# A change to a kernel

A Trainium2 kernel in Tile. Each change is traced through the code before it is run; then its result is given, and at the end why.

## The inputs

From the reference program:

~~~python
kernel_name = 'mk_conv_attn_hybrid_d4_conv_nhwc96_4543e3'
~~~

The reference program's inputs, by name, type and shape:

~~~text
x: float32 [4, 64, 64, 96]
L0_conv_in_proj_w: float32 [384, 96]
L0_conv_conv_w: float32 [192, 1, 3, 3]
L0_conv_conv_b: float32 [192]
L0_conv_x_proj_w: float32 [4, 38, 192]
L0_conv_dt_w: float32 [4, 192, 6]
L0_conv_dt_b: float32 [4, 192]
L0_conv_A_logs: float32 [768, 16]
L0_conv_Ds: float32 [768]
L0_conv_ln_w: float32 [192]
L0_conv_ln_b: float32 [192]
L0_conv_out_proj_w: float32 [96, 192]
L1_conv_in_proj_w: float32 [384, 96]
L1_conv_conv_w: float32 [192, 1, 3, 3]
L1_conv_conv_b: float32 [192]
L1_conv_x_proj_weight: float32 [4, 38, 192]
L1_conv_dt_projs_weight: float32 [4, 192, 6]
L1_conv_dt_projs_bias: float32 [4, 192]
L1_conv_A_logs: float32 [768, 16]
L1_conv_Ds: float32 [768]
L1_conv_ln_gamma: float32 [192]
L1_conv_ln_beta: float32 [192]
L1_conv_out_proj_w: float32 [96, 192]
L2_attn_Wqkv: float32 [96, 288]
L2_attn_bqkv: float32 [288]
L2_attn_Wff: float32 [96, 96]
L2_attn_bff: float32 [96]
L2_ffn_W1: float32 [384, 96]
L2_ffn_b1: float32 [384]
L2_ffn_W2: float32 [96, 384]
L2_ffn_b2: float32 [96]
L3_attn_Wqkv: float32 [96, 288]
L3_attn_bqkv: float32 [288]
L3_attn_Wff: float32 [96, 96]
L3_attn_bff: float32 [96]
L3_ffn_W1: float32 [384, 96]
L3_ffn_b1: float32 [384]
L3_ffn_W2: float32 [96, 384]
L3_ffn_b2: float32 [96]
~~~

## The kernel

This version passes the check below. Parts that the changes do not touch are left out, as marked.

~~~python
from contextlib import ExitStack
import concourse.bass as bass
import concourse.tile as tile
from concourse import mybir
from concourse.masks import make_identity
from concourse._compat import with_exitstack
F32 = mybir.dt.float32
F16 = mybir.dt.float16
BF16 = mybir.dt.bfloat16
F8 = mybir.dt.float8e5
AF = mybir.ActivationFunctionType
ALU = mybir.AluOpType
C = 96
D = 192
N = 16
R = 6
K = 4
HW = 64
L = HW * HW
T = 512
NT = L // T
TB = 1024
NTB = L // TB
J = 3
NG = 2
GN = N // NG
MANUAL = {mybir.EngineType.PE, mybir.EngineType.DVE, mybir.EngineType.Activation, mybir.EngineType.Pool}
POOL_N = (1, 4, 7, 10, 13)
@with_exitstack
def kernel_body(ctx: ExitStack, tc: tile.TileContext, ins, out, layers=(0, 1, 2, 3)):
    nc = tc.nc
    NB = out.shape[0]
    wp = ctx.enter_context(tc.tile_pool(name="wp", bufs=1))
    sp = ctx.enter_context(tc.tile_pool(name="sp", bufs=1))
    ps = ctx.enter_context(tc.tile_pool(name="ps", bufs=1, space=bass.MemoryType.PSUM))
    dr = ctx.enter_context(tc.tile_pool(name="dr", bufs=1, space=bass.MemoryType.DRAM))
    def st(shape, dtype, tag, bufs, name=None):
        return sp.tile(shape, dtype, tag=tag, name=name or tag, bufs=bufs)
    def psB():
        return ps.tile([128, TB], F32, tag="psB", name="psB", bufs=2)
    def psY():
        return ps.tile([128, TB], F32, tag="psY", name="psY", bufs=1)
    def psM(shape):
        return ps.tile(shape, F32, tag="psM", name="psM", bufs=2)
    def rep(shape, name):
        return st(shape, F32, "rep", 11, name)
    def flow(shape, name, dtype=F32):
        return st(shape, dtype, "flow", 6, name)
    def part(shape, name):
        return st(shape, F32, "part", 4, name)
    def wide(shape, name):
        return st(shape, F32, "wide", 4, name)
    def thin(shape, name):
        return st(shape, F32, "thin", 3, name)
    def small(shape, name, dtype=F32):
        return st(shape, dtype, name, 2, name)
    ident = wp.tile([128, 128], F32, tag="ident", name="ident")
    make_identity(nc, ident)
    mhalf = wp.tile([128, 32], F32, tag="mhalf", name="mhalf")
    nc.vector.memset(mhalf, -0.5)
    gmat = wp.tile([C, C], F32, tag="gmat", name="gmat")
    nc.sync.dma_start(gmat, ins["c_gmat"])
    hmask = wp.tile([C, C], F32, tag="hmask", name="hmask")
    nc.sync.dma_start(hmask, ins["c_hmask"])
# ... lines 65 to 68 left out
    sel = wp.tile([96, N, 128], BF16, tag="sel", name="sel")
# ... lines 70 to 75 left out
    ident8 = wp.tile([128, 128], F8, tag="ident8", name="ident8")
    nc.vector.tensor_copy(ident8, ident, saturate=False)
    fold = wp.tile([128, 64], F32, tag="fold", name="fold")
    nc.vector.tensor_add(fold, ident[:, 0:64], ident[:, 64:128])
    minus = wp.tile([96, 2 * N], BF16, tag="minus", name="minus")
    nc.vector.tensor_scalar_mul(minus, m32[0:96], -1.0)
    def per_channel(name, cols, src, tag):
        t = wp.tile([128, J, cols], F32, tag=tag, name=tag)
        for i in range(2):
            nc.sync.dma_start(t[64 * i : 64 * i + 64], src.rearrange("(j c) k -> c j k", c=64))
        return t
    def scan_weights(li):
        p = f"L{li}_"
        a = wp.tile([128, K, J, N // 2], F32, tag=p + "a", name=p + "a")
        for h in range(2):
            for k in range(K):
                for j in range(J):
                    nc.sync.dma_start(
                        a[64 * h : 64 * h + 64, k, j],
                        ins[p + "alog"][k].rearrange("(j c) (q h) -> h j c q", c=64, h=2)[h, j],
                    )
        nc.scalar.activation(a, a, AF.Exp)
        nc.vector.tensor_scalar_mul(a, a, -1.0)
        return {"a": a, "dtb": per_channel("dtb", K, ins[p + "dtb"], p + "dtb")}
    W = {li: scan_weights(li) for li in layers if li < 2}
    def conv_weights(li):
        p = f"L{li}_"
        w = {"cb": per_channel("cb", 1, ins[p + "cb"], p + "cb")}
        wf = w["wf"] = st([C, 9, D], F32, "wf", 1)
        nc.sync.dma_start(wf, ins[p + "cw"].partition_broadcast(C))
        wx = thin([C, D], "wx")
        nc.sync.dma_start(wx, ins[p + "win"][:, 0:D])
        nc.vector.tensor_mul(wf, wf, wx.unsqueeze(1).broadcast_to([C, 9, D]))
        wz = w["wz"] = st([C, D], F32, "wz", 1)
        nc.sync.dma_start(wz, ins[p + "win"][:, D:])
        return w
    def tail_weights(li):
        p = f"L{li}_"
        lnw, lnb, ds = (per_channel(n, m, ins[p + n], p + n) for n, m in (("lnw", 1), ("lnb", 1), ("ds", K)))
        ow = st([128, J, C], F32, "w1", 1, "ow")
        dsum = small([128, J, 1], "dsum")
        dg = st([128, J, 128], F32, "dg", 1)
        for i in range(2):
            nc.sync.dma_start(ow[64 * i : 64 * i + 64], ins[p + "ow"].rearrange("(j c) o -> c j o", c=64))
        nc.vector.reduce_sum(dsum, ds, axis=mybir.AxisListType.X)
        for j in range(J):
            nc.vector.tensor_scalar_mul(dg[:, j, :], ident, dsum[:, j, :])
        return {"ow": ow, "lnw": lnw, "lnb": lnb, "dg": dg}
    def mlp_weights():
        at = [li for li in layers if li >= 2]
        n = max(len(at), 1)
        w1 = st([C, n, 4 * C], F8, "wz", 1, "w1q")
        b1f = st([128, n, 3], F32, "b1f", 1)
        held = st([128, n * (6 * C + 1) + n * 3 * C // 4], F32, "wf", 1, "pj")
        pj = held[:, 0 : n * (6 * C + 1)].rearrange("p (n c) -> p n c", n=n)
        w2 = held[:, n * (6 * C + 1) :].bitcast(F8).rearrange("p (n m c) -> p n m c", n=n, m=3)
        def quantized(q, src, shape):
            t = wide(shape, "wq")
            nc.sync.dma_start(t, src)
            yield False
            yield False
            nc.vector.tensor_copy(q, t, saturate=False)
        for a, li in enumerate(at):
            p = f"L{li}_"
            nc.sync.dma_start(pj[0:C, a, 0 : 2 * C], ins[p + "wqkv"][:, C:])
            nc.sync.dma_start(pj[C : C + 1, a, 0 : 2 * C], ins[p + "bqkv"][:, C:])
            nc.sync.dma_start(pj[0 : C + 1, a, 2 * C : 3 * C + 1], ins[p + "wqt"])
            nc.sync.dma_start(pj[0:C, a, 3 * C + 1 : 4 * C + 1], ins[p + "wff"])
            nc.sync.dma_start(pj[C : C + 1, a, 4 * C + 1 : 5 * C + 1], ins[p + "bff"])
            yield from quantized(w1[:, a], ins[p + "w1"], [C, 4 * C])
            yield from quantized(w2[:, a], ins[p + "w2"].rearrange("(m p) c -> p m c", p=128), [128, 3, C])
            b1 = small([128, 3], "b1q", F8)
            yield from quantized(b1, ins[p + "b1"], [128, 3])
            nc.vector.tensor_copy(b1f[:, a], b1)
            b2 = small([128, C], "b2q", F8)
            yield from quantized(b2, ins[p + "b2"].partition_broadcast(128), [128, C])
            nc.vector.tensor_copy(pj[:, a, 5 * C + 1 :], b2)
            W[li] = {"pj": pj[0 : C + 1, a], "w1": w1[:, a], "w2": w2[:, a], "b1f": b1f[:, a],
                     "b2f": pj[:, a, 5 * C + 1 :]}
    MORE = 2
    eps = wp.tile([128, 1], F32, tag="eps", name="eps")
    nc.vector.memset(eps, 1e-5)
    def conv_pieces(w, xin, xc, zg, done):
        norms = []
        for i in range(2):
            stats = small([C, NT, 6], "gst")
            for t in range(NT):
                xb = thin([C, T], "xb")
                nc.sync.dma_start(xb, xin[i][:, t * T : (t + 1) * T])
                if t:
                    yield False
                nc.vector.bn_stats(stats[:, t, :], xb)
            mv = small([C, 2], "gmv")
            nc.vector.bn_aggr(mv, stats)
            yield False
# ... lines 171 to 188 left out
            shift = small([C, 1], f"gshift{i}")
            nc.vector.scalar_tensor_tensor(shift, mean, -1.0, scale, ALU.mult, ALU.mult)
            norms.append((scale, shift))
        rows = T // HW
        def load(t):
            pads = []
            for i in range(2):
                r0, r1 = t * rows - 1, (t + 1) * rows + 1
                lo, hi = max(r0, 0), min(r1, HW)
                pad = wide([C, rows + 2, HW + 2], "pad")
                nc.vector.memset(pad[:, :, 0:1], 0.0)
                nc.vector.memset(pad[:, :, HW + 1 : HW + 2], 0.0)
                if lo > r0:
                    nc.vector.memset(pad[:, 0, 1 : HW + 1], 0.0)
                if hi < r1:
                    nc.vector.memset(pad[:, rows + 1, 1 : HW + 1], 0.0)
                inner = pad[:, lo - r0 : hi - r0, 1 : HW + 1]
                nc.sync.dma_start(inner, xin[i][:, lo * HW : hi * HW].rearrange("p (r c) -> p r c", c=HW))
                pads.append((pad, inner))
            return pads
        coming = load(0)
# ... lines 210 to 239 left out
                if j == J - 1:
                    done[0] += 1
                yield False
    def tail_pieces(w, units, y, xc, zg, xin, xout, tokens, wide=wide, thin=thin, psM=psM):
        U = 256
        for t in units:
            while t * U >= flushed(y):
                yield False
            tt = slice(t * U, (t + 1) * U)
            yu, xu, yt, zu = (wide([128, J, U], n) for n in ("yu", "xu", "yt", "zu"))
            yt = yt.rearrange("p j (q c) -> p (j q c)", q=2).rearrange("p (q i j c) -> p q i j c", q=2, i=2, j=J)
            yn = yu.rearrange("p j c -> p (j c)").rearrange("p (q j i c) -> p q j i c", q=2, j=J, i=2)
            nc.sync.dma_start(yu, y[:, :, tt])
            nc.sync.dma_start(xu, xc[:, :, tt])
            nc.sync.dma_start(zu, zg[:, :, tt])
            xr = st([C, 2, U], F32, "xr", 1)
            for i in range(2):
                nc.sync.dma_start(xr[:, i, :], xin[i][:, tt])
            yield False
            yield False
            tot, nmean, dev = (small([128, 4], n) for n in ("ytot", "ynm", "ydev"))
            def statistics(q, pt):
                for i in range(2):
                    c = slice(2 * q + i, 2 * q + i + 1)
                    nc.scalar.activation(
                        yt[:, q, i], pt[:, i].rearrange("p (j c) -> p j c", j=J), AF.Copy, accum_out=tot[:, c]
                    )
                c = slice(2 * q, 2 * q + 2)
                nc.scalar.activation(nmean[:, c], tot[:, c], AF.Copy, scale=-1.0 / D)
                for i in range(2):
                    c = slice(2 * q + i, 2 * q + i + 1)
                    nc.scalar.activation(
                        pt[:, i], pt[:, i], AF.Square, bias=nmean[:, c], accum_out=dev[:, c]
                    )
            for q in range(2):
                tok = slice(q * 128, (q + 1) * 128)
                pt = psM([128, 2, D])
                for j in range(J):
                    o = pt[:, :, 64 * j : 64 * j + 64]
                    nc.tensor.matmul(o, yu[:, j, tok], ident, start=True, stop=False)
                    nc.tensor.matmul(o, xu[:, j, tok], w["dg"][:, j, :], start=False, stop=True)
                if q:
                    statistics(0, pts)
                pts = pt
# ... lines 284 to 292 left out
            yield False
            def normalize(q):
                for i in range(2):
                    c = 2 * q + i
                    nc.scalar.activation(
                        yn[:, q, :, i, :], yt[:, q, i], AF.Identity, bias=nb[:, c : c + 1], scale=rstd[:, c : c + 1]
                    )
            normalize(0)
            yield False
            for q in range(2):
                tok = slice(q * 128, (q + 1) * 128)
                at = slice(t * U + q * 128, t * U + (q + 1) * 128)
                pn = psM([128, J, 128])
                for j in range(J):
                    nc.tensor.transpose(pn[:, j, :], yn[:, q, j].rearrange("p i c -> p (i c)"), ident)
                yield True
                for j in range(J):
                    nc.scalar.activation(
                        pn[:, j, :], pn[:, j, :], AF.Identity, bias=w["lnb"][:, j, :], scale=w["lnw"][:, j, :]
                    )
                yield True
                yield True
                gt = thin([128, J, 128], "gt")
                nc.vector.tensor_mul(gt, pn, zu[:, :, tok])
                if q == 0:
                    normalize(1)
                yield True
                xo = thin([128, 2, C] if tokens else [C, 2, 128], "xn")
                pos = [None, None]
                for i in range(2):
                    half = slice(64 * i, 64 * i + 64)
                    po = pos[i] = psM([128, C] if tokens else [C, 128])
                    if tokens:
                        nc.tensor.matmul(po, xr[:, i, tok], ident[0:C, 0:C], start=True, stop=False)
                    else:
                        nc.tensor.matmul(po, ident[0:C, 0:C], xr[:, i, tok], start=True, stop=False)
                    for j in range(J):
                        g, o = gt[half, j, :], w["ow"][half, j, :]
                        g, o = (g, o) if tokens else (o, g)
                        nc.tensor.matmul(po, g, o, start=False, stop=(j == J - 1))
                yield True
                for i in range(2):
                    nc.scalar.copy(xo[:, i, :], pos[i])
                    nc.sync.dma_start(xout[i][at] if tokens else xout[i][:, at], xo[:, i, :])
            if tokens:
                ready[0] = t + 1
    def pieces(li, k, t):
        if li == 0:
            if k in (0, 2):
                tt = t if k == 0 else NTB - 1 - t
                img = lambda v: v[:, tt * TB : (tt + 1) * TB]
                view = lambda v: v if k == 0 else v[:, ::-1]
                return img, [(view, lambda o: o)], lambda py, v: [
                    (py[:, s * T : (s + 1) * T], view(v)[:, s * T : (s + 1) * T]) for s in range(2)
                ]
            cols = TB // HW
            tt = t if k == 1 else NTB - 1 - t
            img = lambda v: v.rearrange("p (h w) -> p h w", w=HW)[:, :, tt * cols : (tt + 1) * cols]
            def view(v):
                v = v.rearrange("p h w -> p w h")
                return v if k == 1 else v[:, ::-1, ::-1]
            return img, [(view, lambda o: o.rearrange("p (w h) -> p w h", h=HW))], lambda py, v: [
                (py[:, s * T : (s + 1) * T], view(v)[:, s * cols // 2 : (s + 1) * cols // 2]) for s in range(2)
            ]
        img = lambda v: v[:, t * TB : (t + 1) * TB]
        if k == 0:
            return img, [(lambda v: v, lambda o: o)], None
        s = 1 << k
        n = TB // (s * HW)
        def by_row(r):
            return (
                lambda v: v.rearrange("p (a i b j) -> p i a b j", i=s, j=s, b=HW // s)[:, r],
                lambda o: o.rearrange("p (a b i j) -> p i a b j", i=s, j=s, b=HW // s)[:, r],
            )
        def by_band(a):
            return (
                lambda v: v.rearrange("p (a i b j) -> p a b i j", i=s, j=s, b=HW // s)[:, a],
                lambda o: o.rearrange("p (a b i j) -> p a b i j", i=s, j=s, b=HW // s)[:, a],
            )
        def resumed(py, v):
            v = v.rearrange("p (a i b j) -> p a b i j", i=s, j=s, b=HW // s)
            return [(py[:, a * TB // n : (a + 1) * TB // n], v[:, a]) for a in range(n)]
        return img, [by_row(r) for r in range(s)] if s < n else [by_band(a) for a in range(n)], resumed
    def imaged(li, k, v):
        return v.rearrange("p (h w) -> p h w", h=HW) if li == 0 and k in (1, 3) else v
    def prepare(ph, k, t):
        li = phases[ph][0]
        img, views, resumed = pieces(li, k, t)
# ... lines 381 to 383 left out
        raws, pps, rests, pds = [], [], [], []
        taken = {}
        def weights():
            if t == 0:
                xp = st([128, J, 76], F32, "xp", 1)
                nc.sync.dma_start(xp, ins[f"L{li}_xp"][k])
                dtw = st([76, J, 128], F32, "dtw", 1)
                nc.sync.dma_start(dtw[64:76], ins[f"L{li}_dtw"][k])
                order[0] = (xp, dtw)
        def load(j):
            if k == 0:
                xs.append(st([128, TB], F32, "xs", 3))
                nc.sync.dma_start(xs[j], img(xcd[ph][:, j, :]))
                return
            r = imaged(li, k, st([128, TB], F32, "delta", 3, "xraw"))
            nc.sync.dma_start(r, img(xcd[ph][:, j, :]))
            raws.append(r)
        def permute(j):
            xs.append(st([128, TB], F32, "xs", 3))
            for src, dst in views:
                nc.scalar.copy(dst(xs[j]), src(raws[j]))
        def project(s, j):
            if j == 0:
                pps.append(psM([76, T]))
            nc.tensor.matmul(
                pps[s], order[0][0][:, j, :], xs[j][:, halves[s]], start=(j == 0), stop=(j == J - 1)
            )
        def rows(s):
            if s == 0:
                p["parts"] = st([96, TB], BF16, "spB", 2)
                p["bc"] = dr.tile([4 * N, TB], F32, tag="bc", name="bc", bufs=2)
# ... lines 415 to 417 left out
        def cut(s, q):
            of = taken.pop(s) if q else pps[s][0 : 2 * N]
            nc.scalar.copy(p["parts"][32 * q : 32 * q + 32, halves[s]], of)
        def take(s, q):
            of = taken[s] = psM([2 * N, T])
            part = slice(0, 32 * q + 32)
            nc.tensor.matmul(of, ident[0 : 2 * N, 0 : 2 * N], rests[s][0 : 2 * N], start=True, stop=False)
            nc.tensor.matmul(of, minus[part], p["parts"][part, halves[s]], start=False, stop=True)
        def steps(s, j):
            pds.append(psM([128, T]))
            nc.tensor.matmul(
                pds[-1], order[0][1][64:76, j, :], rests[s][64:76], start=True, stop=True
            )
        def biased(s, j):
            if s == 0:
                deltas.append(st([128, TB], F32, "delta", 3))
            nc.scalar.activation(
                deltas[j][:, halves[s]], pds[J * s + j], AF.Identity, bias=W[li]["dtb"][:, j, k : k + 1]
            )
        def softplus():
            for j in range(J):
                nc.scalar.activation(deltas[j], deltas[j], AF.Softplus)
        def inputs(j):
            nc.gpsimd.tensor_mul(xs[j], deltas[j], xs[j])
        def twice(key, j, i, h):
            if i == 0 and h == 0:
                p[key][j] = [st([128, TB], F32, "dup", 12, key[:-1]) for _ in range(2)]
            of = (deltas if key == "deltas" else xs)[j]
            nc.sync.dma_start(p[key][j][i][64 * h : 64 * h + 64], of[64 * i : 64 * i + 64])
        plan = {}
        def at(place, what, *arg):
            plan.setdefault(place, []).append((what, *arg))
# ... lines 450 to 483 left out
    def spread(task):
        _, at, v, n = task
        r = reps[at, v, n] = rep([128, TB], "crep" if v else "brep")
        row = 2 * N * v + N * (n % 2) + n - n % 2
        for h in range(2):
            nc.sync.dma_start(r[64 * h : 64 * h + 64], made[at]["bc"][row + h].partition_broadcast(64))
    def begin(i):
        at, g, j, n = tiles[i]
# ... lines 492 to 499 left out
        at, g, j, n = tiles[i]
# ... lines 501 to 506 left out
    def decays(i, out):
        at, g, j, n = tiles[i]
        ph, k, t = blocks[at]
        nc.scalar.activation(
            out, made[at]["deltas"][j][n % 2], AF.Exp, scale=W[phases[ph][0]]["a"][:, k, j, n // 2 : n // 2 + 1]
        )
    def product(i):
        at, g, j, n = tiles[i]
        if n not in POOL_N:
            nc.vector.tensor_mul(scanned[i][0], scanned[i][0], made[at]["dus"][j][n % 2])
    def scan(i):
        at, g, j, n = tiles[i]
# ... lines 519 to 529 left out
    def weigh(i):
        at, g, j, n = tiles[i]
        f = scanned[i][1]
        nc.gpsimd.tensor_mul(f[:, 0:TB], f[:, 1:], reps[at, 1, n])
    def recall(i):
        at, g, j, n = tiles[i]
        ph, k, t = blocks[at]
        if k:
            sums[at, j] = imaged(phases[ph][0], k, part([128, TB], "yold"))
            nc.sync.dma_start(sums[at, j], made[at]["img"](yd[ph][:, j, :]))
    def resume(i):
        at, g, j, n = tiles[i]
        py = sums[at, g, j] = psY()
        if g == 0 and blocks[at][1] == 0:
            return
        old = sums.pop((at, j))
        if g == 0:
            parts = made[at]["resumed"](py, old)
        else:
            parts = [(py[:, s * T : (s + 1) * T], old[:, s * T : (s + 1) * T]) for s in range(2)]
        banks = len(parts) * T // TB
        for m, (o, v) in enumerate(parts):
            nc.tensor.matmul(o, ident, v, start=(m % banks == 0), stop=False)
    def gather(i):
        at, g, j, n = tiles[i]
        py = sums[at, g, j]
        two = [scanned.pop(e)[1] for e in (i - 1, i)]
        fresh = g == 0 and blocks[at][1] == 0 and n == 1
        for s in range(2):
            ss = slice(s * T, (s + 1) * T)
            for e in range(2):
                nc.tensor.matmul(
                    py[64 * e : 64 * e + 64, ss], fold, two[e][:, ss],
                    start=fresh, stop=(n == g * GN + GN - 1),
                )
    def flush(i):
        at, g, j, n = tiles[i]
        ph, k, t = blocks[at]
        py = sums.pop((at, g, j))
        if g < NG - 1:
            sums[at, j] = part([128, TB], "ysum")
            nc.scalar.copy(sums[at, j], py)
            return
        yb = imaged(phases[ph][0], k, part([128, TB], "ynew"))
        for src, dst in made[at]["views"]:
            nc.scalar.copy(src(yb), dst(py))
        nc.sync.dma_start(made[at]["img"](yd[ph][:, j, :]), yb)
    Q = TB // 128
    class Step:
        def __init__(self, engine, us, take=(), give=(), wait=(), mark=None, forks=()):
            self.engine, self.us, self.take, self.give = engine, us, take, give
            self.wait, self.mark, self.forks = wait, mark, forks
    def run(threads, pools):
# ... lines 583 to 596 left out
        while state:
# ... lines 598 to 601 left out
                pools[tag].remove(got[-1])
                s[4][tag] = got[-1]
            got = [slot[1] for slot in got]
            s[0] = at + step.us + 0.15
            if step.engine:
                busy[step.engine] = at + step.us
            for tag in step.give:
# ... lines 609 to 614 left out
            except StopIteration:
                state.remove(s)
    def normed(xt, ones):
        held = yield Step("DVE", 3.1, take=("stats",))
        ts = held[:, 0 : 6 * Q].rearrange("p (q h s) -> p q h s", h=2, s=3)
        for q in range(Q):
            nc.vector.bn_stats(ts[:, q].rearrange("p h s -> p (h s)"), xt[:, q, :])
        dif, tot, dev, rs, rstd, nb = (held[:, m * Q : m * Q + Q] for m in range(6, 12))
        nc.vector.tensor_sub(dif, ts[:, :, 0, 1], ts[:, :, 1, 1])
        nc.vector.tensor_add(tot, ts[:, :, 0, 1], ts[:, :, 1, 1])
        nc.vector.tensor_add(dev, ts[:, :, 0, 2], ts[:, :, 1, 2])
        nc.vector.scalar_tensor_tensor(dif, dif, C / 4, dif, ALU.mult, ALU.mult)
        nc.vector.tensor_add(dev, dev, dif)
        nc.vector.tensor_scalar(rs, dev, 1.0 / C, 1e-5, ALU.mult, ALU.add)
        yield Step("POOL", 1.9)
        nc.gpsimd.tensor_tensor(rstd, rs, mhalf[:, 0:Q], ALU.pow)
        nc.gpsimd.tensor_mul(tot, tot, rstd)
        to = yield Step("ACT", 3.9, take=("tn",) if ones else ("quants",))
        tn = to if ones else to[:, 3, 0 : Q * C].rearrange("p (q c) -> p q c", c=C)
        if ones:
            nc.gpsimd.memset(tn[:, :, C : C + 1], 1.0)
        nc.scalar.activation(nb, tot, AF.Copy, scale=-0.5)
        for q in range(Q):
            nc.scalar.activation(
                tn[:, q, 0:C], xt[:, q, :], AF.Identity, bias=nb[:, q : q + 1], scale=rstd[:, q : q + 1],
                **({} if ones else {"saturate": False})
            )
        pn = yield Step("PE", 2.9 if ones else 1.2, take=("psB",), give=("stats",))
        pn = pn[0 : C + ones]
        for q in range(Q):
            nc.tensor.matmul(
                pn[:, q * 128 : (q + 1) * 128], tn[:, q, :], ident if ones else ident8, start=True, stop=True
            )
        return to, pn
    def gram(b, li, t, xt, pg):
        tn, pn = yield from normed(xt, 1)
        tT = yield Step("ACT", 1.0, take=("tT",), give=("psB",))
        nc.scalar.copy(tT, pn)
        yield Step("PE", 2.2, take=("G",), give=("tn",))
        for q in range(Q):
            nc.tensor.matmul(pg, tn[:, q, :], tn[:, q, :], start=(q == 0), stop=(q == Q - 1))
        yield Step("DVE", 0.3, give=("G",), mark=("gram", b, li, t))
        if (b, li) not in begun:
# ... lines 658 to 663 left out
        for li in ends:
# ... lines 665 to 667 left out
            def product(rows, lhsT, rhs):
                nc.tensor.matmul(pg[0:rows, 0:C], lhsT, rhs, start=True, stop=True)
                return pg[0:rows, 0:C]
# ... lines 671 to 688 left out
    def attended(b, li, xt, tT):
        tag, n = ("psB", Q) if b < NB - 2 else ("psM", Q // 2)
        yield Step(None, 0.0, wait=(("mm", b, li),))
        for a in range(0, Q, n):
            po = yield Step("PE", 0.28 * n, take=(tag,), give=("tT",) if a + n == Q else ())
            po = (po if n == Q else late(po)).rearrange("p (q c) -> p q c", c=128)
            for q in range(n):
                o = (a + q) * 128
                nc.tensor.matmul(po[:, q, 0:C], tT[:, o : o + 128], mixed[b], start=True, stop=True)
            yield Step("DVE", 1.0 if n == Q else 0.6, give=(tag,))
            nc.vector.tensor_add(xt[:, a : a + n, :], po[:, :, 0:C], xt[:, a : a + n, :])
    def feed_forward(key, w, xt):
        quants, pn = yield from normed(xt, 0)
        yield Step("DVE", 1.25, give=("psB",))
        tq, hq = quants[0:C, 0], quants[:, 1:]
        nc.vector.tensor_copy(tq, pn, saturate=False)
        def hidden(m):
            ph = yield Step("PE", 0.7, take=("psB",))
            for h in range(2):
                hh = slice(h * T, (h + 1) * T)
                nc.tensor.matmul(ph[:, hh], w["w1"][:, m * 128 : (m + 1) * 128], tq[:, hh], start=True, stop=True)
            h16 = yield Step("ACT", 1.0, take=("h16",), give=("psB",))
            nc.scalar.copy(h16, ph)
            yield Step("POOL", 1.2)
            nc.gpsimd.tensor_scalar(h16, h16, w["b1f"][:, m : m + 1], 0.0, ALU.add, ALU.max)
            yield Step("DVE", 0.75, give=("h16",), mark=("hq", *key, m))
            nc.vector.tensor_copy(hq[:, m, :], h16, saturate=False)
        def outer(h):
            tag = "O" if key[0] < NB - 2 else "psM"
            pz = yield Step("PE", 1.3, take=(tag,))
            pz = (pz if tag == "O" else late(pz)).rearrange("p (q c) -> p q c", c=128)
            for q in range(4):
                a = 4 * h + q
                for m in range(3):
                    nc.tensor.matmul(
                        pz[:, q, 0:C], hq[:, m, a * 128 : (a + 1) * 128], w["w2"][:, m, :],
                        start=(m == 0), stop=(m == 2),
                    )
            o16 = yield Step("ACT", 0.5, take=("o16",), give=(tag,), mark=("o", *key, h))
            nc.scalar.copy(o16, pz[:, :, 0:C])
            yield Step("POOL", 0.95)
            nc.gpsimd.tensor_add(o16, o16, w["b2f"].unsqueeze(1).broadcast_to([128, 4, C]))
            yield Step("DVE", 0.6, give=("o16",), mark=("x", *key, h))
            xb = xt[:, 4 * h : 4 * h + 4, :]
            nc.vector.tensor_add(xb, o16, xb)
        yield Step(None, 0.0, forks=[hidden(m) for m in range(3)])
        yield Step(None, 0.0, wait=[("hq", *key, m) for m in range(3)], forks=[outer(h) for h in range(2)])
        yield Step(None, 0.0, give=("quants",), wait=[("o", *key, h) for h in range(2)])
        yield Step(None, 0.0, wait=[("x", *key, h) for h in range(2)])
    def quarter(b, t, pg):
        fresh = [("tail", 4 * t + 3)] if b >= NB - 2 else []
        xt = yield Step(None, 4.0, take=("xt",), wait=fresh)
        nc.sync.dma_start(xt, xtd[b][t * TB : (t + 1) * TB].rearrange("(a p) c -> p a c", p=128))
        for m, li in enumerate(ends):
# ... lines 743 to 748 left out
        yield Step(None, 3.0, give=("xt",))
        nc.sync.dma_start(out[b, t * TB : (t + 1) * TB].rearrange("(a p) c -> p a c", p=128), xt)
    def late(m, banks={}):
        if m not in banks:
            banks[m] = psM([128, T])
        return banks[m]
# ... lines 755 to 757 left out
    pairs = NB // 2
    last = max(li for li in layers if li < 2)
    phases = [(li, pair) for li in (0, 1) if li in layers for pair in range(pairs)]
    xcd, zgd, yd = (
        [dr.tile([128, J, L], F32, tag=f"{n}{ph}", name=f"{n}{ph}") for ph in range(len(phases))]
        for n in ("xcd", "zgd", "yd")
    )
    xd = {(li, b): dr.tile([C, L], F32, tag=f"xd{li}{b}", name=f"xd{li}{b}") for li in (0, 1) for b in range(NB)}
    xtd = [dr.tile([L, C], F32, tag=f"xtd{b}", name=f"xtd{b}") for b in range(NB)]
    xof = {b: ins["x"][b] for b in range(NB)}
    xins = []
    for li, pair in phases:
        two = (2 * pair, 2 * pair + 1)
        xins.append([xof[b] for b in two])
        xof.update({b: xd[li, b] for b in two})
    done, ready = [[0] for _ in phases], [0]
    cw, tw = {}, {}
    def conv(ph):
        li = phases[ph][0]
        if li not in cw:
            cw[li] = conv_weights(li)
        yield from conv_pieces(cw[li], xins[ph], xcd[ph], zgd[ph], done[ph])
    def flushed(y):
        return L if y is not yd[-1] else max(0, (now[0] - 8) // per - (len(blocks) - NTB)) * TB
    def tail(ph, units=range(L // 256), **slots):
        li, pair = phases[ph]
        if li not in tw:
            tw[li] = tail_weights(li)
        yield from tail_pieces(
            tw[li], units, yd[ph], xcd[ph], zgd[ph], xins[ph],
            [xtd[2 * pair + i] if li == last else xd[li, 2 * pair + i] for i in range(2)], li == last, **slots
        )
    def behind(ph):
        if ph == 0:
            yield from convs[0]
        if ph + 1 < len(phases) and ph == 0:
            yield from conv(1)
        if ph > 0:
            yield from tail(ph - 1)
            if ph + 1 < len(phases):
                yield from conv(ph + 1)
        if ph + 1 == len(phases):
            yield from mlp_weights()
            yield from tail(ph, range(rest))
    blocks = [(ph, k, t) for ph in range(len(phases)) for k in range(K) for t in range(NTB)]
    tiles = [(at, g, j, n) for at in range(len(blocks)) for g in range(NG) for j in range(J)
             for n in range(g * GN, (g + 1) * GN)]
    per = NG * J * GN
    made, reps, sums, states, scanned, order = {}, {}, {}, {}, {}, [None]
    end = len(tiles)
    now, rest = [0], (L - TB) // 256
    with tc.manual_schedule(engines=MANUAL):
        convs = [conv(0)]
        while done[0][0] < TB // T:
            next(convs[0])
        made[0], plan, kept = prepare(*blocks[0])
        for place in sorted(plan):
            for what, *arg in plan[place]:
                what(*arg)
        aside, holds, todo = None, False, {}
        def advance():
            nonlocal aside, holds
            holds = next(aside, None) if aside is not None else None
            if holds is None:
                aside = None
# ... lines 823 to 885 left out
        bank = psY()
        pg = bank[0 : C + 1, 0 : C + 1]
        def several(n, shape, dtype, tag, bufs, name):
            return [st(shape, dtype, tag, bufs, name) for _ in range(n)]
# ... lines 890 to 913 left out
    for li, (xp, dtw, dtb, lnw, lnb) in names.items():
# ... lines 915 to 921 left out
        both = np.zeros((K, 128, J, 76), np.float32)
        back = np.zeros((K, 12, J, 128), np.float32)
# ... lines 924 to 936 left out
    for li in (2, 3):
# ... lines 938 to 954 left out
def build(a, layers=(0, 1, 2, 3)):
# ... lines 956 to 959 left out
    aps = {
        k: nc.dram_tensor(f"in_{k}", v.shape, mybir.dt.from_np(v.dtype), kind="ExternalInput").ap()
        for k, v in a.items()
    }
    out = nc.dram_tensor("out_0", (a["x"].shape[0], L, C), F32, kind="ExternalOutput").ap()
    with tile.TileContext(nc) as tc:
        kernel_body(tc, aps, out, layers=layers)
    return nc, arrays
def kernel(**inputs):
    from concourse.bass_utils import run_bass_kernel_spmd as run
    a = lay_out(inputs)
    nc, arrays = build(a)
    r = run(nc, [arrays], core_ids=[0])
    return r.results[0]["out_0"].reshape(a["x"].shape[0], HW, HW, C)
~~~

## The check

Each version is built for the chip and then run in the instruction-level simulator with its race detector on. The run must end, and the outputs must be finite and agree with the reference within bounds. A version can fail by a data race, a semaphore race, a deadlock, NaN or inf, wrong values, a read of memory that it has not written, or a refusal by the build. The simulator fills memory that was never written with NaN and refuses most reads of bytes that still belong to an earlier tile. Tile gives a tile its slot at its first write; tiles of one tag take their slots in the order in which the code first writes them, while other ready work may be reordered; a deadlock over slots is found when the kernel is built.

## Change 1, to the kernel above

~~~diff
--- before.py
+++ after.py
@@ -58,6 +58,8 @@
     make_identity(nc, ident)
     mhalf = wp.tile([128, 32], F32, tag="mhalf", name="mhalf")
     nc.vector.memset(mhalf, -0.5)
+    fourth = wp.tile([128, 8], F32, tag="fourth", name="fourth")
+    nc.vector.memset(fourth, 0.25)
     gmat = wp.tile([C, C], F32, tag="gmat", name="gmat")
     nc.sync.dma_start(gmat, ins["c_gmat"])
     hmask = wp.tile([C, C], F32, tag="hmask", name="hmask")
@@ -96,31 +98,33 @@
                     )
         nc.scalar.activation(a, a, AF.Exp)
         nc.vector.tensor_scalar_mul(a, a, -1.0)
-        return {"a": a, "dtb": per_channel("dtb", K, ins[p + "dtb"], p + "dtb")}
-    W = {li: scan_weights(li) for li in layers if li < 2}
+        return {"a": a, "dtb": per_channel("dtb", K, ins[p + "dtb"], p + "dtb"),
+                "ds": per_channel("ds", K, ins[p + "ds"], p + "ds")}
+    W = {}
     def conv_weights(li):
         p = f"L{li}_"
         w = {"cb": per_channel("cb", 1, ins[p + "cb"], p + "cb")}
         wf = w["wf"] = st([C, 9, D], F32, "wf", 1)
         nc.sync.dma_start(wf, ins[p + "cw"].partition_broadcast(C))
-        wx = thin([C, D], "wx")
+        wx = st([C, D], F32, "wx", 1)
         nc.sync.dma_start(wx, ins[p + "win"][:, 0:D])
-        nc.vector.tensor_mul(wf, wf, wx.unsqueeze(1).broadcast_to([C, 9, D]))
         wz = w["wz"] = st([C, D], F32, "wz", 1)
         nc.sync.dma_start(wz, ins[p + "win"][:, D:])
+        w["join"] = lambda: nc.vector.tensor_mul(wf, wf, wx.unsqueeze(1).broadcast_to([C, 9, D]))
         return w
+    def skips(li):
+        dsum = small([128, J, 1], "dsum")
+        nc.vector.reduce_sum(dsum, W[li]["ds"], axis=mybir.AxisListType.X)
+        dg = W[li]["dg"] = st([128, J, 128], F32, "dg", 1)
+        for j in range(J):
+            nc.scalar.activation(dg[:, j, :], ident, AF.Copy, scale=dsum[:, j, :])
     def tail_weights(li):
         p = f"L{li}_"
-        lnw, lnb, ds = (per_channel(n, m, ins[p + n], p + n) for n, m in (("lnw", 1), ("lnb", 1), ("ds", K)))
+        lnw, lnb = (per_channel(n, 1, ins[p + n], p + n) for n in ("lnw", "lnb"))
         ow = st([128, J, C], F32, "w1", 1, "ow")
-        dsum = small([128, J, 1], "dsum")
-        dg = st([128, J, 128], F32, "dg", 1)
         for i in range(2):
             nc.sync.dma_start(ow[64 * i : 64 * i + 64], ins[p + "ow"].rearrange("(j c) o -> c j o", c=64))
-        nc.vector.reduce_sum(dsum, ds, axis=mybir.AxisListType.X)
-        for j in range(J):
-            nc.vector.tensor_scalar_mul(dg[:, j, :], ident, dsum[:, j, :])
-        return {"ow": ow, "lnw": lnw, "lnb": lnb, "dg": dg}
+        return {"ow": ow, "lnw": lnw, "lnb": lnb}
     def mlp_weights():
         at = [li for li in layers if li >= 2]
         n = max(len(at), 1)
@@ -157,14 +161,21 @@
     nc.vector.memset(eps, 1e-5)
     def conv_pieces(w, xin, xc, zg, done):
         norms = []
+        def part_of(n):
+            xb = wide([C, T], "xb")
+            nc.sync.dma_start(xb, xin[n // NT][:, n % NT * T : (n % NT + 1) * T])
+            return xb
+        xbs = [part_of(n) for n in range(3)]
+        yield False
+        yield False
         for i in range(2):
             stats = small([C, NT, 6], "gst")
             for t in range(NT):
-                xb = thin([C, T], "xb")
-                nc.sync.dma_start(xb, xin[i][:, t * T : (t + 1) * T])
                 if t:
                     yield False
-                nc.vector.bn_stats(stats[:, t, :], xb)
+                nc.vector.bn_stats(stats[:, t, :], xbs.pop(0))
+                if i * NT + t + 3 < 2 * NT:
+                    xbs.append(part_of(i * NT + t + 3))
             mv = small([C, 2], "gmv")
             nc.vector.bn_aggr(mv, stats)
             yield False
@@ -189,6 +200,8 @@
             shift = small([C, 1], f"gshift{i}")
             nc.vector.scalar_tensor_tensor(shift, mean, -1.0, scale, ALU.mult, ALU.mult)
             norms.append((scale, shift))
+        if "join" in w:
+            w.pop("join")()
         rows = T // HW
         def load(t):
             pads = []
@@ -240,23 +253,30 @@
                 if j == J - 1:
                     done[0] += 1
                 yield False
-    def tail_pieces(w, units, y, xc, zg, xin, xout, tokens, wide=wide, thin=thin, psM=psM):
+    def tail_pieces(w, units, y, zg, xin, xout, tokens):
         U = 256
+        def load(t):
+            tt = slice(t * U, (t + 1) * U)
+            yu, zu = (wide([128, J, U], n) for n in ("yu", "zu"))
+            nc.sync.dma_start(yu, y[:, :, tt])
+            nc.sync.dma_start(zu, zg[:, :, tt])
+            return yu, zu
+        coming = None
         for t in units:
-            while t * U >= flushed(y):
+            tt = slice(t * U, (t + 1) * U)
+            if coming is None:
+                while t * U >= flushed(y):
+                    yield False
+                coming = load(t)
                 yield False
-            tt = slice(t * U, (t + 1) * U)
-            yu, xu, yt, zu = (wide([128, J, U], n) for n in ("yu", "xu", "yt", "zu"))
+                yield False
+            (yu, zu), coming = coming, None
+            yt = wide([128, J, U], "yt")
             yt = yt.rearrange("p j (q c) -> p (j q c)", q=2).rearrange("p (q i j c) -> p q i j c", q=2, i=2, j=J)
             yn = yu.rearrange("p j c -> p (j c)").rearrange("p (q j i c) -> p q j i c", q=2, j=J, i=2)
-            nc.sync.dma_start(yu, y[:, :, tt])
-            nc.sync.dma_start(xu, xc[:, :, tt])
-            nc.sync.dma_start(zu, zg[:, :, tt])
             xr = st([C, 2, U], F32, "xr", 1)
             for i in range(2):
                 nc.sync.dma_start(xr[:, i, :], xin[i][:, tt])
-            yield False
-            yield False
             tot, nmean, dev = (small([128, 4], n) for n in ("ytot", "ynm", "ydev"))
             def statistics(q, pt):
                 for i in range(2):
@@ -272,12 +292,11 @@
                         pt[:, i], pt[:, i], AF.Square, bias=nmean[:, c], accum_out=dev[:, c]
                     )
             for q in range(2):
-                tok = slice(q * 128, (q + 1) * 128)
                 pt = psM([128, 2, D])
                 for j in range(J):
-                    o = pt[:, :, 64 * j : 64 * j + 64]
-                    nc.tensor.matmul(o, yu[:, j, tok], ident, start=True, stop=False)
-                    nc.tensor.matmul(o, xu[:, j, tok], w["dg"][:, j, :], start=False, stop=True)
+                    nc.tensor.matmul(
+                        pt[:, :, 64 * j : 64 * j + 64], yu[:, j, q * 128 : (q + 1) * 128], ident, start=True, stop=True
+                    )
                 if q:
                     statistics(0, pts)
                 pts = pt
@@ -297,45 +316,67 @@
                     nc.scalar.activation(
                         yn[:, q, :, i, :], yt[:, q, i], AF.Identity, bias=nb[:, c : c + 1], scale=rstd[:, c : c + 1]
                     )
-            normalize(0)
-            yield False
-            for q in range(2):
-                tok = slice(q * 128, (q + 1) * 128)
-                at = slice(t * U + q * 128, t * U + (q + 1) * 128)
+            def back(q):
                 pn = psM([128, J, 128])
                 for j in range(J):
                     nc.tensor.transpose(pn[:, j, :], yn[:, q, j].rearrange("p i c -> p (i c)"), ident)
-                yield True
+                return pn
+            def scaled(pn):
                 for j in range(J):
                     nc.scalar.activation(
                         pn[:, j, :], pn[:, j, :], AF.Identity, bias=w["lnb"][:, j, :], scale=w["lnw"][:, j, :]
                     )
-                yield True
-                yield True
-                gt = thin([128, J, 128], "gt")
-                nc.vector.tensor_mul(gt, pn, zu[:, :, tok])
-                if q == 0:
-                    normalize(1)
-                yield True
-                xo = thin([128, 2, C] if tokens else [C, 2, 128], "xn")
-                pos = [None, None]
+            def gate(q, pn):
+                g = zu[:, :, q * 128 : (q + 1) * 128]
+                nc.vector.tensor_mul(g, pn, g)
+            normalize(0)
+            yield False
+            pn0 = back(0)
+            normalize(1)
+            yield True
+            scaled(pn0)
+            pn1 = back(1)
+            yield True
+            scaled(pn1)
+            yield True
+            gate(0, pn0)
+            n = units.index(t) + 1
+            if n < len(units) and units[n] * U < flushed(y):
+                coming = load(units[n])
+            yield True
+            gate(1, pn1)
+            yield True
+            if tokens:
+                xo = thin([128, 2, 2, C], "xn")
+                pos = []
                 for i in range(2):
                     half = slice(64 * i, 64 * i + 64)
-                    po = pos[i] = psM([128, C] if tokens else [C, 128])
-                    if tokens:
-                        nc.tensor.matmul(po, xr[:, i, tok], ident[0:C, 0:C], start=True, stop=False)
-                    else:
-                        nc.tensor.matmul(po, ident[0:C, 0:C], xr[:, i, tok], start=True, stop=False)
+                    pos.append(psM([128, 2, 128]))
+                    for q in range(2):
+                        tok = slice(q * 128, (q + 1) * 128)
+                        o = pos[i][:, q, 0:C]
+                        nc.tensor.matmul(o, xr[:, i, tok], ident[0:C, 0:C], start=True, stop=False)
+                        for j in range(J):
+                            nc.tensor.matmul(o, zu[half, j, tok], w["ow"][half, j, :], start=False, stop=(j == J - 1))
+                    yield True
+                for i in range(2):
+                    nc.scalar.copy(xo[:, i], pos[i][:, :, 0:C])
+                    nc.sync.dma_start(xout[i][tt].rearrange("(q p) c -> p q c", p=128), xo[:, i])
+                ready[0] = t + 1
+            else:
+                xo = thin([C, 2, U], "xn")
+                pos = []
+                for i in range(2):
+                    half = slice(64 * i, 64 * i + 64)
+                    pos.append(psM([C, U]))
+                    nc.tensor.matmul(pos[i], ident[0:C, 0:C], xr[:, i, :], start=True, stop=False)
                     for j in range(J):
-                        g, o = gt[half, j, :], w["ow"][half, j, :]
-                        g, o = (g, o) if tokens else (o, g)
-                        nc.tensor.matmul(po, g, o, start=False, stop=(j == J - 1))
-                yield True
+                        nc.tensor.matmul(pos[i], w["ow"][half, j, :], zu[half, j, :], start=False, stop=(j == J - 1))
+                    yield True
                 for i in range(2):
                     nc.scalar.copy(xo[:, i, :], pos[i])
-                    nc.sync.dma_start(xout[i][at] if tokens else xout[i][:, at], xo[:, i, :])
-            if tokens:
-                ready[0] = t + 1
+                    nc.sync.dma_start(xout[i][:, tt], xo[:, i, :])
+            yield False
     def pieces(li, k, t):
         if li == 0:
             if k in (0, 2):
@@ -384,6 +425,10 @@
         raws, pps, rests, pds = [], [], [], []
         taken = {}
         def weights():
+            if li not in W:
+                W[li] = scan_weights(li)
+            if t == 0 and k == 0 and "dg" not in W[li]:
+                skips(li)
             if t == 0:
                 xp = st([128, J, 76], F32, "xp", 1)
                 nc.sync.dma_start(xp, ins[f"L{li}_xp"][k])
@@ -534,33 +579,31 @@
     def recall(i):
         at, g, j, n = tiles[i]
         ph, k, t = blocks[at]
-        if k:
-            sums[at, j] = imaged(phases[ph][0], k, part([128, TB], "yold"))
-            nc.sync.dma_start(sums[at, j], made[at]["img"](yd[ph][:, j, :]))
+        sums[at, j] = imaged(phases[ph][0], k, part([128, TB], "yold"))
+        nc.sync.dma_start(sums[at, j], made[at]["img"]((yd if k else xcd)[ph][:, j, :]))
     def resume(i):
         at, g, j, n = tiles[i]
+        ph, k, t = blocks[at]
         py = sums[at, g, j] = psY()
-        if g == 0 and blocks[at][1] == 0:
-            return
         old = sums.pop((at, j))
-        if g == 0:
+        of = W[phases[ph][0]]["dg"][:, j, :] if g == 0 and k == 0 else ident
+        if g == 0 and k:
             parts = made[at]["resumed"](py, old)
         else:
             parts = [(py[:, s * T : (s + 1) * T], old[:, s * T : (s + 1) * T]) for s in range(2)]
         banks = len(parts) * T // TB
         for m, (o, v) in enumerate(parts):
-            nc.tensor.matmul(o, ident, v, start=(m % banks == 0), stop=False)
+            nc.tensor.matmul(o, of, v, start=(m % banks == 0), stop=False)
     def gather(i):
         at, g, j, n = tiles[i]
         py = sums[at, g, j]
         two = [scanned.pop(e)[1] for e in (i - 1, i)]
-        fresh = g == 0 and blocks[at][1] == 0 and n == 1
         for s in range(2):
             ss = slice(s * T, (s + 1) * T)
             for e in range(2):
                 nc.tensor.matmul(
                     py[64 * e : 64 * e + 64, ss], fold, two[e][:, ss],
-                    start=fresh, stop=(n == g * GN + GN - 1),
+                    start=False, stop=(n == g * GN + GN - 1),
                 )
     def flush(i):
         at, g, j, n = tiles[i]
@@ -602,7 +645,7 @@
                 pools[tag].remove(got[-1])
                 s[4][tag] = got[-1]
             got = [slot[1] for slot in got]
-            s[0] = at + step.us + 0.15
+            s[0] = at + step.us + (0.4 if step.engine == "PE" else 0.15)
             if step.engine:
                 busy[step.engine] = at + step.us
             for tag in step.give:
@@ -615,18 +658,19 @@
             except StopIteration:
                 state.remove(s)
     def normed(xt, ones):
-        held = yield Step("DVE", 3.1, take=("stats",))
+        held = yield Step("DVE", 2.0, take=("stats",))
         ts = held[:, 0 : 6 * Q].rearrange("p (q h s) -> p q h s", h=2, s=3)
         for q in range(Q):
             nc.vector.bn_stats(ts[:, q].rearrange("p h s -> p (h s)"), xt[:, q, :])
+        yield Step("POOL", 3.4)
         dif, tot, dev, rs, rstd, nb = (held[:, m * Q : m * Q + Q] for m in range(6, 12))
-        nc.vector.tensor_sub(dif, ts[:, :, 0, 1], ts[:, :, 1, 1])
-        nc.vector.tensor_add(tot, ts[:, :, 0, 1], ts[:, :, 1, 1])
-        nc.vector.tensor_add(dev, ts[:, :, 0, 2], ts[:, :, 1, 2])
-        nc.vector.scalar_tensor_tensor(dif, dif, C / 4, dif, ALU.mult, ALU.mult)
-        nc.vector.tensor_add(dev, dev, dif)
-        nc.vector.tensor_scalar(rs, dev, 1.0 / C, 1e-5, ALU.mult, ALU.add)
-        yield Step("POOL", 1.9)
+        nc.gpsimd.tensor_sub(dif, ts[:, :, 0, 1], ts[:, :, 1, 1])
+        nc.gpsimd.tensor_add(tot, ts[:, :, 0, 1], ts[:, :, 1, 1])
+        nc.gpsimd.tensor_add(dev, ts[:, :, 0, 2], ts[:, :, 1, 2])
+        nc.gpsimd.tensor_mul(dif, dif, dif)
+        nc.gpsimd.tensor_scalar(dev, dev, 1.0 / C, 1e-5, ALU.mult, ALU.add)
+        nc.gpsimd.tensor_mul(dif, dif, fourth[:, 0:Q])
+        nc.gpsimd.tensor_add(rs, dev, dif)
         nc.gpsimd.tensor_tensor(rstd, rs, mhalf[:, 0:Q], ALU.pow)
         nc.gpsimd.tensor_mul(tot, tot, rstd)
         to = yield Step("ACT", 3.9, take=("tn",) if ones else ("quants",))
@@ -639,7 +683,7 @@
                 tn[:, q, 0:C], xt[:, q, :], AF.Identity, bias=nb[:, q : q + 1], scale=rstd[:, q : q + 1],
                 **({} if ones else {"saturate": False})
             )
-        pn = yield Step("PE", 2.9 if ones else 1.2, take=("psB",), give=("stats",))
+        pn = yield Step("PE", 1.5 if ones else 1.0, take=("psB",), give=("stats",))
         pn = pn[0 : C + ones]
         for q in range(Q):
             nc.tensor.matmul(
@@ -650,7 +694,7 @@
         tn, pn = yield from normed(xt, 1)
         tT = yield Step("ACT", 1.0, take=("tT",), give=("psB",))
         nc.scalar.copy(tT, pn)
-        yield Step("PE", 2.2, take=("G",), give=("tn",))
+        yield Step("PE", 1.1, take=("G",), give=("tn",))
         for q in range(Q):
             nc.tensor.matmul(pg, tn[:, q, :], tn[:, q, :], start=(q == 0), stop=(q == Q - 1))
         yield Step("DVE", 0.3, give=("G",), mark=("gram", b, li, t))
@@ -690,12 +734,12 @@
         tag, n = ("psB", Q) if b < NB - 2 else ("psM", Q // 2)
         yield Step(None, 0.0, wait=(("mm", b, li),))
         for a in range(0, Q, n):
-            po = yield Step("PE", 0.28 * n, take=(tag,), give=("tT",) if a + n == Q else ())
+            po = yield Step("PE", 0.18 * n, take=(tag,), give=("tT",) if a + n == Q else ())
             po = (po if n == Q else late(po)).rearrange("p (q c) -> p q c", c=128)
             for q in range(n):
                 o = (a + q) * 128
                 nc.tensor.matmul(po[:, q, 0:C], tT[:, o : o + 128], mixed[b], start=True, stop=True)
-            yield Step("DVE", 1.0 if n == Q else 0.6, give=(tag,))
+            yield Step("DVE", 1.0 if n == Q else 0.65, give=(tag,))
             nc.vector.tensor_add(xt[:, a : a + n, :], po[:, :, 0:C], xt[:, a : a + n, :])
     def feed_forward(key, w, xt):
         quants, pn = yield from normed(xt, 0)
@@ -709,13 +753,13 @@
                 nc.tensor.matmul(ph[:, hh], w["w1"][:, m * 128 : (m + 1) * 128], tq[:, hh], start=True, stop=True)
             h16 = yield Step("ACT", 1.0, take=("h16",), give=("psB",))
             nc.scalar.copy(h16, ph)
-            yield Step("POOL", 1.2)
-            nc.gpsimd.tensor_scalar(h16, h16, w["b1f"][:, m : m + 1], 0.0, ALU.add, ALU.max)
-            yield Step("DVE", 0.75, give=("h16",), mark=("hq", *key, m))
+            yield Step("DVE", 0.6)
+            nc.vector.tensor_scalar(h16, h16, w["b1f"][:, m : m + 1], 0.0, ALU.add, ALU.max)
+            yield Step("DVE", 0.9, give=("h16",), mark=("hq", *key, m))
             nc.vector.tensor_copy(hq[:, m, :], h16, saturate=False)
         def outer(h):
             tag = "O" if key[0] < NB - 2 else "psM"
-            pz = yield Step("PE", 1.3, take=(tag,))
+            pz = yield Step("PE", 1.0, take=(tag,))
             pz = (pz if tag == "O" else late(pz)).rearrange("p (q c) -> p q c", c=128)
             for q in range(4):
                 a = 4 * h + q
@@ -728,9 +772,9 @@
             nc.scalar.copy(o16, pz[:, :, 0:C])
             yield Step("POOL", 0.95)
             nc.gpsimd.tensor_add(o16, o16, w["b2f"].unsqueeze(1).broadcast_to([128, 4, C]))
-            yield Step("DVE", 0.6, give=("o16",), mark=("x", *key, h))
+            yield Step("POOL", 0.95, give=("o16",), mark=("x", *key, h))
             xb = xt[:, 4 * h : 4 * h + 4, :]
-            nc.vector.tensor_add(xb, o16, xb)
+            nc.gpsimd.tensor_add(xb, o16, xb)
         yield Step(None, 0.0, forks=[hidden(m) for m in range(3)])
         yield Step(None, 0.0, wait=[("hq", *key, m) for m in range(3)], forks=[outer(h) for h in range(2)])
         yield Step(None, 0.0, give=("quants",), wait=[("o", *key, h) for h in range(2)])
@@ -779,13 +823,13 @@
         yield from conv_pieces(cw[li], xins[ph], xcd[ph], zgd[ph], done[ph])
     def flushed(y):
         return L if y is not yd[-1] else max(0, (now[0] - 8) // per - (len(blocks) - NTB)) * TB
-    def tail(ph, units=range(L // 256), **slots):
+    def tail(ph, units=range(L // 256)):
         li, pair = phases[ph]
         if li not in tw:
             tw[li] = tail_weights(li)
         yield from tail_pieces(
-            tw[li], units, yd[ph], xcd[ph], zgd[ph], xins[ph],
-            [xtd[2 * pair + i] if li == last else xd[li, 2 * pair + i] for i in range(2)], li == last, **slots
+            tw[li], units, yd[ph], zgd[ph], xins[ph],
+            [xtd[2 * pair + i] if li == last else xd[li, 2 * pair + i] for i in range(2)], li == last
         )
     def behind(ph):
         if ph == 0:
@@ -811,6 +855,8 @@
         while done[0][0] < TB // T:
             next(convs[0])
         made[0], plan, kept = prepare(*blocks[0])
+        if len(phases) > pairs:
+            W[phases[-1][0]] = scan_weights(phases[-1][0])
         for place in sorted(plan):
             for what, *arg in plan[place]:
                 what(*arg)
~~~

### Trace

**Step 1. Hunks in order.**
- `fourth` [128,8] added in `wp`, memset to 0.25.
- `scan_weights` also loads `ds`; `W = {}` becomes lazy.
- `conv_weights`: `wx` gets its own tag with 1 buf; the multiply is deferred as `join`.
- `skips(li)` builds `dsum` and, on ScalarE, `dg` (tag "dg", 1 buf); `tail_weights` loses them.
- `conv_pieces`: `xb` moves to "wide" (4 bufs) with a prefetch of 3; `join` runs after the norms.
- `tail_pieces`: `xu`, `gt` and `**slots` go; `yu`, `zu` are prefetched; the psM order is now pn0, pn1, pos[0], pos[1]; `xo` doubles.
- `weights` calls `scan_weights` and `skips`.
- `recall`, `resume`, `gather`: at k==0, psY is seeded with `dg` times `xcd`; `start=False` always.
- Step costs change; the `normed` arithmetic moves to GpSimd; `hidden` and `outer` swap engines.
- `tail` signature; an extra `scan_weights` after the first `prepare`.

**Step 2. Is `W` filled before it is read?** `prepare` only queues `weights` through `plan`. `W[1]` is set right after the first `prepare`, and `W[0]` is set when the plan runs `weights`. `biased` needs `order[0]` products, which `weights` sets, so it follows. `resume` reads `W[..]["dg"]` at the first tile of each `j` with g=0 of a k=0 block, after the block's `weights`. `mlp_weights` writes only keys 2 and 3. The plan order and `remaining` are left out; a direct `W[li]` read or a `tail(..., wide=...)` call there cannot be seen.

**Step 3. The single "dg" slot.** `[xtd[2 * pair + i]...]` and `NB - 2` suggest two pairs, so phases (0,0), (0,1), (1,0), (1,1). Layer 0's `dg` is last read by `resume` in block (1, k=0, t=3). Layer 1's `dg` is written in `weights` of block (2,0,0), prepared 12 blocks later. The test `"dg" not in W[li]` stops a rewrite for the second pair. The readers are long done, so no cycle forms. `small` "dsum" has 2 bufs for 2 uses. `activation(dg, ident, AF.Copy, scale=dsum[:, j, :])` uses an fp32 [128,1] pointer scale with no bias. The Trainium skill's "ScalarE: Activation LUTs" allows per-partition pointer operands for scale. A builder limit on Copy is not stated there.

**Step 4. Is the skip term the same?** Before: `xu.T @ dg` gave token × channel x·dsum, added to the transposed y. Now: `matmul(o, dg[:, j, :], old)` is diag(dsum_j) @ xc in channel × token layout. For k==0, `img` is `v[:, t*TB:(t+1)*TB]` in both layers (`tt = t if k == 0`), with identity views, so `py` column c is token t·1024+c. The term enters y once, at k=0, g=0, and later directions carry it through `yd`. `imaged` leaves k=0 flat. Layer 1's `resumed` is None at k=0, and `if g == 0 and k` avoids it.

**Step 5. psY flags.** `parts` has 2 entries; `banks = 2*512//1024 = 1`, so both matmuls start, one per bank, over all 128 partitions. The Trainium skill's "PSUM — Partial Sum Buffer" states that a starting matmul clears its bank's bits on the written quadrants and sets them on its columns. All 512 columns are written, so `gather` with `start=False` adds on both 64-partition halves. `recall(i)` has no printed caller. The old `if k:` inside suggests it is called for k==0 too; if it were not, `sums.pop((at, j))` would raise. That line is left out. "part" now sees at k=0 the sequence that k>0 already has.

**Step 6. `xb` prefetch.** Tiles 0, 1, 2 are loaded. At n=0: `bn_stats` on tile 0, then load 3. At n=12: load 15. At n=13: 16<16 is false. That makes 16 loads and 16 pops. Tile n+3 takes the slot of tile n−1, whose reader is already issued. [96,512] fp32 is 2048 B, below the 3072 B of `yu`. Before `conv(ph+1)` the tail has ended with `coming` None. In `conv(1)`, `cw[0]` is reused with `join` popped, and `wf` is already multiplied. `join` comes before `load(0)` and so before the conv matmuls. `wf` of layer 1 is written after conv(1) has ended.

**Step 7. "wide" in the tail, in write order.** Unit 0: yu0, zu0 (DMA), yt0 (`statistics`). After `gate(0)`: yu1 takes the fourth slot. zu1 needs the slot of one of yu0, zu0, yt0. yu0 (`yn`) is last read by `back(1)`, and yt0 by `normalize(1)`; both are issued earlier. If slots come from a free pool, zu1 takes one of these. If they rotate, tile 4 reuses tile 0 = yu0, which is also free. Then yt1 (tile 5) reuses zu0, whose last readers are the `pos` matmuls, issued before unit 1. yu2 (tile 6) reuses yt0. zu2 (tile 7) reuses yu1, after unit 1's `back(1)`. yt2 reuses zu1. The pattern repeats without a cycle. On the last unit `n < len(units)` fails. `units[n] * U < flushed(y)` keeps the prefetch behind the flush of `yd[-1]`.

**Step 8. psM with 2 bufs.** pt0 and pt1 are freed by `statistics`. pn0 takes pt0's slot and pn1 takes pt1's. `pos[0]` waits on `gate(0)`, `pos[1]` on `gate(1)`; both are issued earlier on VectorE. While both slots are held, main-loop psM users (`project`, `take`, `steps`) must not be written. The yields from `back(0)` through the `pos` loop are all `True`, and the old code also held both `pos` tiles across a `yield True`. The closing `yield False` comes after both copies. The hold is longer now. How `holds` gates the prepare steps lies in lines 823–885, left out.

**Step 9. Tail PSUM values and hazards.** `pt[:, :, 64j:64j+64]` are single start/stop matmuls, 1536 B per tile. `normalize(1)` writes `yn[:, 1]`, flat columns 384–767 of `yu`, after all six `pt` matmuls have read `yu`. `back(0)` reads columns 0–383. `gate` is in place with one PSUM input. With tokens, `pos[i]` is [128,2,128], 1024 B. q=1's start clears the bits after q=0's group has finished, and matmuls complete in order, so q=0's data stays. The copy reads only `0:C`, which is written. Without tokens, [96,256] is 1024 B, with moving size 256. Row halves i=0 and i=1 have separate tiles. Within one tile, a 96-row matmul followed by 64-row matmuls is the unchanged combination of tile sizes. Token index q·128+p matches `"(q p) c -> p q c"`.

**Step 10. `normed` on GpSimd.** Old: (dev + dif²·C/4)/C + eps. New: dev/C + eps + dif²·0.25. These are equal. `fourth[:, 0:8]` covers Q=8. `held` carries SBUF operands, since GpSimd already read `rs` and `tot`. The Trainium skill's "GPSIMD Engine Reference" warns about partitions written by a different core; here each partition is read by the core that wrote it. `h16`, `o16` and `xb` are SBUF, so the bar on PSUM for GpSimd does not stand in the way of either engine swap. The `give` marks stay on the last users.

**Step 11. Space.** `wx` adds 768 B, `fourth` 32 B, and `xr` is unchanged. `xo` is 2·2·96·4 = 1536 B with tokens and 2·256·4 = 2048 B without. The old "thin" maximum was 2048 B (`xb`), so it does not grow. The full total cannot be formed from the printed lines. Growth is under 1 KiB.

**Step 12. Weighing.** No printed line leads to a fault. The open risks are, in order: a build refusal (unseen `remaining`, pointer scale on Copy, SBUF margin), then a psM slot cycle under the manual schedule. The riskiest new access is the prefetch `coming = load(units[n])` into "wide" while zu is live. It is closed by its place after `back(1)` and `normalize(1)` and by the `flushed(y)` test. A pass is expected.

Verdict before the run: it passes the check (chance of passing: 66 in 100).

### Result

The version passed the check.

## Why change 1 passed

A near version failed with a data race:

~~~text
PsumBankConflict: PSUM bank conflict (core 0): PE WRITE(psM_39953) and the earlier PE WRITE(psM_39953) both use PSUM bank 0, partitions 0-31, and nothing orders them: the earlier instruction is PE instruction #15476 and engine PE is only synchronized with PE instructions through #15452. PSUM collision: two Tensor Engine matmuls from different row tiles (stationary operands at SBUF partitions 0 and 64, tiling mode 64x128) write the same PSUM bank quadrant (partitions 0-127 and 0-127) without ordering. The PE array runs different row tiles of one tiling mode concurrently; on trn2 this is NRT error 1004 (PSUM_COLLISION) at 4 or more fp32 columns per matmul and silently wrong sums at 1-2 columns [cut]
~~~

From that version to this one (the hunks that bear on the fault; 3 others are left out):

~~~diff
--- before.py
+++ after.py
@@ -346,17 +348,18 @@
             yield True
             if tokens:
-                po = psM([128, 2, 2, 128])
                 xo = thin([128, 2, 2, C], "xn")
+                pos = []
                 for i in range(2):
                     half = slice(64 * i, 64 * i + 64)
+                    pos.append(psM([128, 2, 128]))
                     for q in range(2):
                         tok = slice(q * 128, (q + 1) * 128)
-                        o = po[:, i, q, 0:C]
+                        o = pos[i][:, q, 0:C]
                         nc.tensor.matmul(o, xr[:, i, tok], ident[0:C, 0:C], start=True, stop=False)
                         for j in range(J):
                             nc.tensor.matmul(o, zu[half, j, tok], w["ow"][half, j, :], start=False, stop=(j == J - 1))
                     yield True
-                nc.scalar.copy(xo, po[:, :, :, 0:C])
                 for i in range(2):
+                    nc.scalar.copy(xo[:, i], pos[i][:, :, 0:C])
                     nc.sync.dma_start(xout[i][tt].rearrange("(q p) c -> p q c", p=128), xo[:, i])
                 ready[0] = t + 1
~~~

The most fragile place is the `tokens` branch of `tail_pieces`. Its stationary operand `zu[half, j, tok]` starts at partition 0 for i=0 and at partition 64 for i=1, so the two halves are different row tiles, and both write all 128 output partitions. The rule stands in the message and in the Trainium skill's "PSUM — Partial Sum Buffer", which agree: unordered matmuls from different row tiles of one tiling mode must not write the same PSUM bank quadrant.

The near version had `po = psM([128, 2, 2, 128])`, 2·2·128·4 = 2048 B, a single bank for both halves. The message reports "partitions 0 and 64, tiling mode 64x128" on psM_39953, with #15476 unsynchronized. It names no source line. Among the printed matmuls that write one psM tile, only an i=0 and an i=1 `zu[half, j, tok]` matmul into `po` are 64-row matmuls with stationary operands at partitions 0 and 64. The detector did not count the 96-row start matmul that stands between the halves as ordering them.

This version has `pos.append(psM([128, 2, 128]))` inside the `i` loop. Each half gets its own tile of 1024 B. A psM slot is a whole bank, since `psM([128, T])` is 2048 B, and `bufs=2` gives one slot per half. Both `q` groups of a tile use the same `half`. The original kernel was protected the same way, by `po = pos[i] = psM(...)`. A chip run of this version: not run.

The trace in hindsight. Step 9 decided it with "Row halves i=0 and i=1 have separate tiles", though it gave no rule for that line. Step 12 ranked the "wide" prefetch as the riskiest access and did not list the row-tile conflict that the near version shows.

Steps 2, 5 and 8 rested on left-out lines (plan order, the caller of `recall`, `holds`). Step 3 guessed two pairs, and its "12 blocks later" depends on when a block is prepared. Step 9 closed the 96-row then 64-row mix on unchanged code.

The pass settles, for the build and the simulator, the pointer scale on Copy, the SBUF margin, `remaining` and the psM slot cycle.

To carry over. When a change regroups the PSUM outputs of matmuls whose operands start at partitions 0 and 64, check that each row half still writes its own PSUM tile and bank. Queue order on TensorE does not keep different row tiles of one tiling mode apart.
